# Hand-scheduled five-engine kernel for conditioned attention plus LoRA and mixture-of-experts layers, pipelined over the batch

A Trainium2 kernel in raw Bass, reviewed for correctness before it was run.

## The reference

~~~python
import numpy as np
import jax
import jax.numpy as jnp
def _softmax(x, axis=-1):
    return jax.nn.softmax(x, axis=axis)
def _gelu(x):
    return jax.nn.gelu(x, approximate=True)
def _silu(x):
    return jax.nn.silu(x)
def _sigmoid(x):
    return jax.nn.sigmoid(x)
def _layernorm(x, axis=-1, eps=1e-05):
    m = jnp.mean(x, axis=axis, keepdims=True)
    v = jnp.var(x, axis=axis, keepdims=True)
    return (x - m) / jnp.sqrt(v + eps)
def _scatter_add(tgt, idx, src, axis=0):
    return tgt.at[idx].add(src)
def _segment_sum(src, seg, n):
    return jax.ops.segment_sum(src, seg, n)
kernel_name = 'mk_adaln_attn_ffn_d1_seqx_r8_3f3c92'
def setup_inputs(seed: int=0):
    np.random.seed(seed)
    _w = jnp.asarray
    def _rec_inputs():
        import jax
        import jax.numpy as jnp
        _rk = jax.random.key(seed)
        x = -0.000125 + 0.9999 * jax.random.normal(jax.random.fold_in(_rk, 1), (8, 128, 512), jnp.float32)
        _lenS = 128 - jax.random.randint(jax.random.fold_in(_rk, 7), (8,), 0, max(1, 128 // 4) + 1, jnp.int32)
        _lenS2 = 128 - jax.random.randint(jax.random.fold_in(_rk, 8), (8,), 0, max(1, 128 // 4) + 1, jnp.int32)
        itok_B_3_7 = jax.random.randint(jax.random.fold_in(_rk, 11), (8,), 3, 8, jnp.int32)
        itok_B_0_2 = jax.random.randint(jax.random.fold_in(_rk, 12), (8,), 0, 3, jnp.int32)
        return (x, itok_B_3_7, itok_B_0_2)
    x, itok_B_3_7, itok_B_0_2 = _rec_inputs()
    def _L0_cond_setup():
        import jax, jax.numpy as jnp
        import numpy as np
        MAX_LORAS, OUT, IN = (8, 512, 512)
        B, S = (4, 256)
        key = jax.random.key(seed)
        k1, k2, k3 = jax.random.split(key, 3)
        x = jax.random.normal(k1, (B, S, IN), dtype=jnp.float32)
        weight = jax.random.normal(k2, (MAX_LORAS, OUT, IN), dtype=jnp.float32) * 0.02
        adapter_ids = jax.random.randint(k3, (B,), 0, MAX_LORAS, dtype=jnp.int32)
        return {'x': x, 'weight': weight, 'adapter_ids': adapter_ids}
    _L0_cond_all = _L0_cond_setup()
    _L0_cond_in = {k: v for k, v in _L0_cond_all.items() if k in ('weight',)}
    del _L0_cond_all
    def _L0_attn_setup():
        import jax, jax.numpy as jnp
        import numpy as np
        D_IN = 512
        D_OUT = 512
        HEADS = 32
        KV_GROUPS = 8
        HEAD_DIM = D_OUT // HEADS
        GROUP_SIZE = HEADS // KV_GROUPS
        CONTEXT_LEN = 512
        ROPE_BASE = 10000.0
        BATCH, TOKENS = (1, 256)
        def _rope_tables(context_length, head_dim, theta_base):
            inv_freq = 1.0 / theta_base ** (np.arange(0, head_dim, 2)[:head_dim // 2].astype(np.float32) / head_dim)
            pos = np.arange(context_length, dtype=np.float32)
            angles = pos[:, None] * inv_freq[None, :]
            angles = np.concatenate([angles, angles], axis=1)
            return (jnp.asarray(np.cos(angles), jnp.float32), jnp.asarray(np.sin(angles), jnp.float32))
        def _apply_rope(x, cos, sin):
            hd = x.shape[-1]
            x1, x2 = (x[..., :hd // 2], x[..., hd // 2:])
            rotated = jnp.concatenate([-x2, x1], axis=-1)
            return x * cos + rotated * sin
        key = jax.random.key(seed)
        kx, kq, kk, kv, ko = jax.random.split(key, 5)
        s = 0.02
        x = jax.random.normal(kx, (BATCH, TOKENS, D_IN), jnp.float32)
        Wq = jax.random.normal(kq, (D_IN, D_OUT), jnp.float32) * s
        Wk = jax.random.normal(kk, (D_IN, KV_GROUPS * HEAD_DIM), jnp.float32) * s
        Wv = jax.random.normal(kv, (D_IN, KV_GROUPS * HEAD_DIM), jnp.float32) * s
        Wo = jax.random.normal(ko, (D_OUT, D_OUT), jnp.float32) * s
        cos, sin = _rope_tables(CONTEXT_LEN, HEAD_DIM, ROPE_BASE)
        return {'x': x, 'Wq': Wq, 'Wk': Wk, 'Wv': Wv, 'Wo': Wo, 'cos': cos, 'sin': sin}
    _L0_attn_all = _L0_attn_setup()
    _L0_attn_in = {k: v for k, v in _L0_attn_all.items() if k in ('Wq', 'Wk', 'Wv', 'Wo', 'cos', 'sin')}
    del _L0_attn_all
    def _L0_cond2_setup():
        import jax, jax.numpy as jnp
        import numpy as np
        B, S, D_IN, D_OUT = (4, 256, 512, 512)
        R, NUM_LABELERS = (32, 5)
        LORA_SCALING = 16 / 32
        key = jax.random.key(seed)
        k1, k2, k3, k4, k5 = jax.random.split(key, 5)
        x = jax.random.normal(k1, (B, S, D_IN), dtype=jnp.float32)
        labeler_index = jax.random.randint(k2, (B,), 0, NUM_LABELERS, dtype=jnp.int64)
        W = jax.random.normal(k3, (D_OUT, D_IN), dtype=jnp.float32) * 0.02
        lora_A = jax.random.normal(k4, (NUM_LABELERS, D_IN, R), dtype=jnp.float32) * 0.02
        lora_B_w = jax.random.normal(k5, (D_OUT, R), dtype=jnp.float32) * 0.02
        return {'x': x, 'labeler_index': labeler_index, 'W': W, 'lora_A': lora_A, 'lora_B_w': lora_B_w}
    _L0_cond2_all = _L0_cond2_setup()
    _L0_cond2_in = {k: v for k, v in _L0_cond2_all.items() if k in ('W', 'lora_A', 'lora_B_w')}
    del _L0_cond2_all
    def _L0_ffn_setup():
        import jax, jax.numpy as jnp
        import numpy as np
        NUM_EXPERTS = 8
        TOP_K = 2
        RANK = 16
        LORA_ALPHA = 32
        SCALING = LORA_ALPHA / RANK
        key = jax.random.key(seed)
        ks = jax.random.split(key, 6)
        B, S, D_IN, D_OUT = (4, 256, 512, 512)
        x = jax.random.normal(ks[0], (B, S, D_IN), dtype=jnp.float32)
        W_base = jax.random.normal(ks[1], (D_OUT, D_IN), dtype=jnp.float32) * 0.02
        b_base = jax.random.normal(ks[2], (D_OUT,), dtype=jnp.float32) * 0.02
        W_router = jax.random.normal(ks[3], (NUM_EXPERTS, D_IN), dtype=jnp.float32) * 0.02
        A = jax.random.normal(ks[4], (NUM_EXPERTS, RANK, D_IN), dtype=jnp.float32) * 0.02
        Bm = jax.random.normal(ks[5], (D_OUT, RANK), dtype=jnp.float32) * 0.02
        Bm = jnp.broadcast_to(Bm, (NUM_EXPERTS, D_OUT, RANK)) * jnp.arange(1, NUM_EXPERTS + 1, dtype=jnp.float32)[:, None, None] * 0.2
        return {'x': x, 'W_base': W_base, 'b_base': b_base, 'W_router': W_router, 'A': A, 'B': Bm}
    _L0_ffn_all = _L0_ffn_setup()
    _L0_ffn_in = {k: v for k, v in _L0_ffn_all.items() if k in ('W_base', 'b_base', 'W_router', 'A', 'B')}
    del _L0_ffn_all
    return {'x': x, 'itok_B_3_7': itok_B_3_7, 'itok_B_0_2': itok_B_0_2, 'L0_cond_weight': _L0_cond_in['weight'], 'L0_attn_Wq': _L0_attn_in['Wq'], 'L0_attn_Wk': _L0_attn_in['Wk'], 'L0_attn_Wv': _L0_attn_in['Wv'], 'L0_attn_Wo': _L0_attn_in['Wo'], 'L0_attn_cos': _L0_attn_in['cos'], 'L0_attn_sin': _L0_attn_in['sin'], 'L0_cond2_W': _L0_cond2_in['W'], 'L0_cond2_lora_A': _L0_cond2_in['lora_A'], 'L0_cond2_lora_B_w': _L0_cond2_in['lora_B_w'], 'L0_ffn_W_base': _L0_ffn_in['W_base'], 'L0_ffn_b_base': _L0_ffn_in['b_base'], 'L0_ffn_W_router': _L0_ffn_in['W_router'], 'L0_ffn_A': _L0_ffn_in['A'], 'L0_ffn_B': _L0_ffn_in['B']}
def reference(x, itok_B_3_7, itok_B_0_2, L0_cond_weight, L0_attn_Wq, L0_attn_Wk, L0_attn_Wv, L0_attn_Wo, L0_attn_cos, L0_attn_sin, L0_cond2_W, L0_cond2_lora_A, L0_cond2_lora_B_w, L0_ffn_W_base, L0_ffn_b_base, L0_ffn_W_router, L0_ffn_A, L0_ffn_B):
    import jax
    import jax.numpy as jnp
    def _L0_cond_ref(x, weight, adapter_ids):
        import jax, jax.numpy as jnp
        import numpy as np
        MAX_LORAS, OUT, IN = (8, 512, 512)
        B, S = (4, 256)
        w = weight[adapter_ids]
        return jnp.einsum('bsi,boi->bso', x, w)
    def _L0_attn_ref(x, Wq, Wk, Wv, Wo, cos, sin):
        import jax, jax.numpy as jnp
        import numpy as np
        D_IN = 512
        D_OUT = 512
        HEADS = 32
        KV_GROUPS = 8
        HEAD_DIM = D_OUT // HEADS
        GROUP_SIZE = HEADS // KV_GROUPS
        CONTEXT_LEN = 512
        ROPE_BASE = 10000.0
        BATCH, TOKENS = (1, 256)
        def _rope_tables(context_length, head_dim, theta_base):
            inv_freq = 1.0 / theta_base ** (np.arange(0, head_dim, 2)[:head_dim // 2].astype(np.float32) / head_dim)
            pos = np.arange(context_length, dtype=np.float32)
            angles = pos[:, None] * inv_freq[None, :]
            angles = np.concatenate([angles, angles], axis=1)
            return (jnp.asarray(np.cos(angles), jnp.float32), jnp.asarray(np.sin(angles), jnp.float32))
        def _apply_rope(x, cos, sin):
            hd = x.shape[-1]
            x1, x2 = (x[..., :hd // 2], x[..., hd // 2:])
            rotated = jnp.concatenate([-x2, x1], axis=-1)
            return x * cos + rotated * sin
        B, T, _ = x.shape
        q = (x @ Wq).reshape(B, T, HEADS, HEAD_DIM).transpose(0, 2, 1, 3)
        k = (x @ Wk).reshape(B, T, KV_GROUPS, HEAD_DIM).transpose(0, 2, 1, 3)
        v = (x @ Wv).reshape(B, T, KV_GROUPS, HEAD_DIM).transpose(0, 2, 1, 3)
        cos_t, sin_t = (cos[:T], sin[:T])
        q = _apply_rope(q, cos_t, sin_t)
        k = _apply_rope(k, cos_t, sin_t)
        qg = q.reshape(B, KV_GROUPS, GROUP_SIZE, T, HEAD_DIM)
        scores = jnp.einsum('bgptd,bgsd->bgpts', qg, k)
        causal = jnp.triu(jnp.ones((T, T), bool), k=1)
        scores = jnp.where(causal, -jnp.inf, scores)
        weights = jax.nn.softmax(scores / jnp.sqrt(jnp.float32(HEAD_DIM)), axis=-1)
        ctx = jnp.einsum('bgpts,bgsd->bgptd', weights, v)
        ctx = ctx.reshape(B, HEADS, T, HEAD_DIM).transpose(0, 2, 1, 3).reshape(B, T, D_OUT)
        return ctx @ Wo
    def _L0_cond2_ref(x, labeler_index, W, lora_A, lora_B_w):
        import jax, jax.numpy as jnp
        import numpy as np
        B, S, D_IN, D_OUT = (4, 256, 512, 512)
        R, NUM_LABELERS = (32, 5)
        LORA_SCALING = 16 / 32
        base = jnp.einsum('bsi,oi->bso', x, W)
        labelers_A = lora_A[labeler_index]
        low = jnp.einsum('bsi,bir->bsr', x, labelers_A)
        delta = jnp.einsum('bsr,or->bso', low, lora_B_w) * LORA_SCALING
        return base + delta
    def _L0_ffn_ref(x, W_base, b_base, W_router, A, B):
        import jax, jax.numpy as jnp
        import numpy as np
        NUM_EXPERTS = 8
        TOP_K = 2
        RANK = 16
        LORA_ALPHA = 32
        SCALING = LORA_ALPHA / RANK
        bs, seq, d_in = x.shape
        T = bs * seq
        xf = x.reshape(T, d_in)
        base = xf @ W_base.T + b_base
        logits = xf @ W_router.T
        rw, sel = jax.lax.top_k(logits, TOP_K)
        rw = jax.nn.softmax(rw, axis=-1)
        onehot = jax.nn.one_hot(sel, NUM_EXPERTS, dtype=rw.dtype)
        w = jnp.einsum('tk,tke->te', rw, onehot)
        h = jnp.einsum('td,erd->ter', xf, A)
        lora = jnp.einsum('ter,te,eor->to', h, w, B) * SCALING
        return (base + lora).reshape(bs, seq, -1)
    x = x + _L0_attn_ref(_L0_cond_ref(x, L0_cond_weight, itok_B_3_7), L0_attn_Wq, L0_attn_Wk, L0_attn_Wv, L0_attn_Wo, L0_attn_cos, L0_attn_sin)
    x = x + _L0_ffn_ref(_L0_cond2_ref(x, itok_B_0_2, L0_cond2_W, L0_cond2_lora_A, L0_cond2_lora_B_w), L0_ffn_W_base, L0_ffn_b_base, L0_ffn_W_router, L0_ffn_A, L0_ffn_B)
    return x
_drawn_inputs = setup_inputs
def setup_inputs(seed=0):
    import zlib
    import numpy as np
    out = dict(_drawn_inputs(seed))
    spreads = {}
    factors = {'L0_cond_weight': 2.94,
     'L0_attn_Wq': 8.0,
     'L0_attn_Wk': 8.0,
     'L0_attn_Wv': 2.905,
     'L0_attn_Wo': 2.96,
     'L0_attn_cos': 8.0,
     'L0_attn_sin': 8.0,
     'L0_cond2_lora_A': 4.674,
     'L0_cond2_lora_B_w': 4.578,
     'L0_ffn_b_base': 2.905,
     'L0_ffn_W_router': 2.757}
    for name, (base, spread) in spreads.items():
        noise = np.random.default_rng([zlib.crc32(name.encode()), seed]).standard_normal(out[name].shape)
        drawn = base * np.exp(spread * noise) if base else spread * noise
        out[name] = jnp.asarray(drawn.astype(out[name].dtype))
    for name, factor in factors.items():
        out[name] = (out[name] * factor).astype(out[name].dtype)
    return out
~~~

## The kernel

A first version; none has passed the check yet.

The kernel runs the whole block for eight sequences on one core. Each trip overlaps the projection of the next sequence, the attention of the current one and the feed-forward part of the previous one. Dense products use float32r high and low halves in three matmuls, to stay near fp32 accuracy. All engines are ordered by hand-counted semaphores, with the first and last trips peeled off a register loop. Some SBUF is shared (`spare`, `rope_a`) so that the weights common to all sequences stay resident.

~~~python
from contextlib import ExitStack
import concourse.bass as bass
from concourse import mybir
ALU = mybir.AluOpType
ACT = mybir.ActivationFunctionType
AX_X = mybir.AxisListType.X
F32 = mybir.dt.float32
F32R = mybir.dt.float32r
BF16 = mybir.dt.bfloat16
U32 = mybir.dt.uint32
I32 = mybir.dt.int32
P = 128
MASKED = -3.0e38
def build_program(nc, x, x_t, cond_ids, lora_ids, cond_w_t, w_q, w_kv, w_o, cos, sin, w2_t, lora_a, lora_b_t,
                  base_t, base_bias, router_t, experts_a_t, experts_b, out):
    BATCH, T, D = x.shape
    assert T == P
    KT = D // P
    HD = cos.shape[1]
    KV = w_kv.shape[1] // 2
    GROUPS = KV // HD
    PER = D // KV
    HEADS = GROUPS * PER
    PAIRS = GROUPS // 2
    assert KV == P and 2 * HD == 32
    CHUNKS = 2 * PER
    EXPERTS = router_t.shape[1]
    RANK = experts_a_t.shape[1] // EXPERTS
    LR = lora_a.shape[2]
    GATES = EXPERTS + EXPERTS * RANK
    NCOND, NLORA = cond_w_t.shape[0], lora_a.shape[0]
    QK = D + KV
    QKV = D + 2 * KV
    FFN = GATES + D
    SCORE_SCALE = float(HD) ** -0.5
    LORA_SCALE = 16 / 32
    MOE_SCALE = 32 / 16
    with ExitStack() as ctx:
        def sb(name, shape, dt=F32):
            return ctx.enter_context(nc.sbuf_tensor(name, shape, dt))
        def sem(name):
            return ctx.enter_context(nc.semaphore(name))
        class Pair:
            def __init__(self, name, shape):
                self.hi, self.lo = sb(name + "_hi", shape, F32R), sb(name + "_lo", shape, F32R)
        bank = [ctx.enter_context(nc.psum_tensor(f"bank{i}", [P, 512], F32)) for i in range(8)]
        scores_ps = bank[0:2]
        probs_t_ps = bank[2:4]
        ctx_ps = bank[4]
        x_ps = bank[5]
        y_ps = bank[6]
        z_ps = bank[7]
        qkv_w = Pair("qkv_w", [P, KT, QKV])
        o_w = Pair("o_w", [P, KT, D])
        w2 = Pair("w2", [P, KT, D])
        ffn_w = Pair("ffn_w", [P, KT, FFN])
        lora_b = Pair("lora_b", [P, D])
        moe_b = Pair("moe_b", [P, D])
        stage_a = sb("stage_a", [P, KT * QKV])
        stage_b = sb("stage_b", [P, KT * D])
        spare = sb("spare", [P, 2, D])
        stage_c = spare
        cond_raw = sb("cond_raw", [P, KT, D])
        cond_w = Pair("cond_w", [P, KT, D])
        a_raw = sb("a_raw", [P, KT, LR])
        lora_aw = Pair("lora_aw", [P, KT, P])
        bias_row = sb("bias_row", [P, D])
        ids = sb("ids", [1, 2 * BATCH], I32)
        ident = sb("ident", [P, P])
        ident_bf = sb("ident_bf", [P, P], BF16)
        causal = sb("causal", [P, 4, P], BF16)
        own_group = sb("own_group", [P, GROUPS])
        rope_cos = sb("rope_cos", [P, HD])
        rope_sin = sb("rope_sin", [P, HD])
        expert_no = sb("expert_no", [P, EXPERTS])
        xt_raw = sb("xt_raw", [P, KT, P])
        xt = Pair("xt", [P, KT, P])
        x_nat = sb("x_nat", [P, D])
        turn = sb("turn", [P, D])
        c_t = Pair("c_t", [P, KT, P])
        rope_a = sb("rope_a", [P, QK])
        rope_b = sb("rope_b", [P, QK])
        qk = sb("qk", [P, QK])
        q_t = Pair("q_t", [P, PER, P])
        k_t = Pair("k_t", [P, P])
        k_diag = Pair("k_diag", [P, GROUPS, P])
        v_pad = [sb(f"v_pad{e}", [P, PAIRS, 2, HD]) for e in range(2)]
        neg_max = sb("neg_max", [P, HEADS])
        sums = sb("sums", [P, HEADS])
        inv_sum = sb("inv_sum", [P, HEADS])
        probs = [sb(f"probs{i}", [P, PAIRS, P]) for i in range(2)]
        probs_t = [sb(f"probs_t{i}", [P, PAIRS, P]) for i in range(2)]
        inv_wide, ctx_n = spare[:, 0, :], spare[:, 1, :]
        inv_t = rope_a[:, 0:D]
        ctx_t = Pair("ctx_t", [P, PER, P])
        x1 = sb("x1", [P, D])
        x1_bias = sb("x1_bias", [P, D])
        x1_t = Pair("x1_t", [P, KT, P])
        low_t = Pair("low_t", [P, P])
        c2_t = Pair("c2_t", [P, KT, P])
        logits = sb("logits", [P, EXPERTS])
        top = sb("top", [P, 8])
        top_at = sb("top_at", [P, 8], U32)
        top_no = sb("top_no", [P, 2])
        neg_top = sb("neg_top", [P, 1])
        top_less = sb("top_less", [P, 2])
        top_exp = sb("top_exp", [P, 2])
        top_sum = sb("top_sum", [P, 1])
        top_inv = sb("top_inv", [P, 1])
        top_w = sb("top_w", [P, 2])
        pick = sb("pick", [P, 2, EXPERTS])
        gate = sb("gate", [P, EXPERTS])
        hidden = sb("hidden", [P, EXPERTS * RANK])
        hidden_t = Pair("hidden_t", [P, P])
        out_sb = sb("out_sb", [P, D])
        ids_in, tables_in, bias_in = sem("ids_in"), sem("tables_in"), sem("bias_in")
        cond_in, xt_in, x_in, a_in = sem("cond_in"), sem("xt_in"), sem("x_in"), sem("a_in")
        qkv_in, o_in, w2_in, ffn_in, b_in = sem("qkv_in"), sem("o_in"), sem("w2_in"), sem("ffn_in"), sem("b_in")
        out_free = sem("out_free")
        zeroed, tables_made, sin_signed = sem("zeroed"), sem("tables_made"), sem("sin_signed")
        qkv_hi, o_hi, w2_hi, ffn_hi, b_hi = sem("qkv_hi"), sem("o_hi"), sem("w2_hi"), sem("ffn_hi"), sem("b_hi")
        qkv_lo, o_lo, w2_lo, ffn_lo, b_lo = sem("qkv_lo"), sem("o_lo"), sem("w2_lo"), sem("ffn_lo"), sem("b_lo")
        cond_hi, cond_lo, xt_hi, xt_lo = sem("cond_hi"), sem("cond_lo"), sem("xt_hi"), sem("xt_lo")
        a_hi, a_lo = sem("a_hi"), sem("a_lo")
        c_done, c_copied, ct_done, ct_hi, ct_lo = (sem("c_done"), sem("c_copied"), sem("ct_done"), sem("ct_hi"),
                                                   sem("ct_lo"))
        qkv_done, rope_mul, v_ready, qk_ready = sem("qkv_done"), sem("rope_mul"), sem("v_ready"), sem("qk_ready")
        kt_done, qt_done, kt_hi, kt_lo = sem("kt_done"), sem("qt_done"), sem("kt_hi"), sem("kt_lo")
        kd_hi, kd_lo, qt_hi, qt_lo = sem("kd_hi"), sem("kd_lo"), sem("qt_hi"), sem("qt_lo")
        scored, maxed, exped, pt_done = sem("scored"), sem("maxed"), sem("exped"), sem("pt_done")
        pt_even, pt_odd, ctx_done = sem("pt_even"), sem("pt_odd"), sem("ctx_done")
        inverted, inv_ready, inv_t_done, inv_t_ready = (sem("inverted"), sem("inv_ready"), sem("inv_t_done"),
                                                        sem("inv_t_ready"))
        ctx_normed, ctx_hi, ctx_lo = sem("ctx_normed"), sem("ctx_hi"), sem("ctx_lo")
        attn_done, x1_ready, x1b_ready = sem("attn_done"), sem("x1_ready"), sem("x1b_ready")
        x1t_done, x1t_hi, x1t_lo = sem("x1t_done"), sem("x1t_hi"), sem("x1t_lo")
        low_done, low_hi, low_lo = sem("low_done"), sem("low_hi"), sem("low_lo")
        c2_done, c2_copied, c2t_done, c2t_hi, c2t_lo = (sem("c2_done"), sem("c2_copied"), sem("c2t_done"),
                                                        sem("c2t_hi"), sem("c2t_lo"))
        gates_done, gating, top_exped, hidden_ready = (sem("gates_done"), sem("gating"), sem("top_exped"),
                                                       sem("hidden_ready"))
        ht_done, ht_hi, ht_lo, ffn_done, out_ready = (sem("ht_done"), sem("ht_hi"), sem("ht_lo"), sem("ffn_done"),
                                                      sem("out_ready"))
        f32 = lambda ap: ap.bitcast(F32)
        flat = lambda t: t[:, :, :].rearrange("p a b -> p (a b)")
        def iterations(eng, iteration):
            iteration(-1, front=True, attend=False, back=False)
            iteration(0, front=True, attend=True, back=False)
            with eng.Fori(1, BATCH - 1) as t:
                iteration(t, front=True, attend=True, back=True)
            iteration(BATCH - 1, front=False, attend=True, back=True)
            iteration(BATCH, front=False, attend=False, back=True)
        block = ctx.enter_context(nc.Block())
        @block.sync
        def _(sp):
            def load_cond(f, n):
                sp.dma_start(cond_raw[:, :, :], cond_w_t[bass.ds(n, 1), :, :].rearrange("a (k p) o -> p (a k) o", p=P)
                             ).then_inc(cond_in, 16)
                sp.dma_start(xt_raw[:, :, :], x_t[bass.ds(f, 1), :, :].rearrange("a (k p) s -> p (a k) s", p=P)
                             ).then_inc(xt_in, 16)
            def iteration(t, front, attend, back):
                f, r = t + 1, t - 1
                if front:
                    n = sp.value_load(ids[0:1, bass.ds(f, 1)], min_val=0, max_val=NCOND - 1)
                    if attend:
                        sp.wait_ge(cond_lo, KT * f)
                        sp.wait_ge(xt_lo, f)
                        sp.wait_ge(ids_in, 32)
                    load_cond(f, n)
                if not attend and front:
                    stage_qkv = stage_a[:, :].rearrange("p (k n) -> p k n", k=KT)
                    sp.dma_start(stage_qkv[:, :, 0:D], w_q.rearrange("(k p) n -> p k n", p=P)).then_inc(qkv_in, 16)
                    sp.dma_start(stage_qkv[:, :, D:QKV], w_kv.rearrange("(k p) n -> p k n", p=P)).then_inc(qkv_in, 16)
                    sp.dma_start(rope_cos[:, :], cos[0:P, :]).then_inc(tables_in, 16)
                    sp.dma_start(rope_sin[:, :], sin[0:P, :]).then_inc(tables_in, 16)
                if attend and not back:
                    stage_3 = stage_b[:, :].rearrange("p (k n) -> p k n", k=KT)
                    sp.dma_start(stage_3, w_o.rearrange("(k p) n -> p k n", p=P)).then_inc(o_in, 16)
                    sp.dma_start(bias_row[:, :], base_bias.partition_broadcast(P)).then_inc(bias_in, 16)
                    sp.dma_start(stage_c[0:LR, 0, :], lora_b_t).then_inc(b_in, 16)
                    sp.dma_start(stage_c[:, 1, :], experts_b).then_inc(b_in, 16)
                    sp.wait_ge(qkv_lo, 1)
                    stage_ffn = stage_a[:, 0:KT * FFN].rearrange("p (k n) -> p k n", k=KT)
                    for src, at in ((router_t, 0), (experts_a_t, EXPERTS), (base_t, GATES)):
                        sp.dma_start(stage_ffn[:, :, at:at + src.shape[1]], src.rearrange("(k p) n -> p k n", p=P)
                                     ).then_inc(ffn_in, 16)
                    sp.wait_ge(o_lo, 1)
                    sp.dma_start(stage_3, w2_t.rearrange("(k p) n -> p k n", p=P)).then_inc(w2_in, 16)
                if attend:
                    n = sp.value_load(ids[0:1, bass.ds(t + BATCH, 1)], min_val=0, max_val=NLORA - 1)
                    if back:
                        sp.wait_ge(x1_ready, t)
                        sp.wait_ge(a_lo, t)
                        sp.wait_ge(ids_in, 32)
                    sp.dma_start(x_nat[:, :], x[bass.ds(t, 1), :, :].rearrange("a s d -> s (a d)")).then_inc(x_in, 16)
                    sp.dma_start(a_raw[:, :, :], lora_a[bass.ds(n, 1), :, :].rearrange("a (k p) r -> p (a k) r", p=P)
                                 ).then_inc(a_in, 16)
                if back:
                    sp.wait_ge(out_ready, r + 1)
                    sp.wait_ge(ids_in, 32)
                    sp.dma_start(out[bass.ds(r, 1), :, :].rearrange("a s d -> s (a d)"), out_sb[:, :]
                                 ).then_inc(out_free, 16)
            sp.dma_start(ids[0:1, 0:BATCH], cond_ids.rearrange("(a n) -> a n", a=1)).then_inc(ids_in, 16)
            sp.dma_start(ids[0:1, BATCH:2 * BATCH], lora_ids.rearrange("(a n) -> a n", a=1)).then_inc(ids_in, 16)
            sp.wait_ge(ids_in, 32)
            iterations(sp, iteration)
            sp.wait_ge(out_free, 16 * (BATCH + 1))
        @block.gpsimd
        def _(pool):
            def subtract(pair, raw, hi_at=slice(None)):
                return pool.tensor_tensor(pair.lo, raw, f32(pair.hi), ALU.subtract)
            def tables():
                pool.memset(ident[:, :], 0.0).then_inc(zeroed, 1)
                pool.memset(ident_bf[:, :], 0.0).then_inc(zeroed, 1)
                pool.memset(causal[:, :, :], 0.0).then_inc(zeroed, 1)
                pool.memset(own_group[:, :], 1.0).then_inc(zeroed, 1)
                for e in range(2):
                    pool.memset(v_pad[e][:, :, :, :], 0.0).then_inc(zeroed, 1)
                for half in (lora_b.hi, lora_b.lo):
                    pool.memset(half[:, :].bitcast(F32), 0.0).then_inc(zeroed, 1)
                for half in (lora_aw.hi, lora_aw.lo):
                    pool.memset(half[:, :, :].bitcast(F32), 0.0).then_inc(zeroed, 1)
                pool.iota(expert_no[:, :], [[1, EXPERTS]], base=0, channel_multiplier=0,
                          allow_small_or_imprecise_dtypes=True).then_inc(zeroed, 1)
                pool.memset(out_sb[:, :], 0.0).then_inc(out_free, 16)
                pool.wait_ge(zeroed, 4)
                for tile in (ident, ident_bf):
                    pool.affine_select(out=tile[:, :], in_=tile[:, :], compare_op=ALU.not_equal, fill=1.0, base=0,
                                       pattern=[[-1, P]], channel_multiplier=1).then_inc(tables_made, 1)
                pool.affine_select(out=causal[:, :, :], in_=causal[:, :, :], compare_op=ALU.is_ge, fill=MASKED,
                                   base=0, pattern=[[0, 4], [-1, P]], channel_multiplier=1).then_inc(tables_made, 1)
                grp = own_group[:, :].rearrange("p (e j) -> p e j", e=2)
                pool.affine_select(out=grp, in_=grp, compare_op=ALU.is_ge, fill=0.0, base=0,
                                   pattern=[[-HD, 2], [-2 * HD, PAIRS]], channel_multiplier=1
                                   ).then_inc(tables_made, 1)
                pool.wait_ge(tables_made, 4)
                pool.affine_select(out=grp, in_=grp, compare_op=ALU.is_ge, fill=0.0, base=HD - 1,
                                   pattern=[[HD, 2], [2 * HD, PAIRS]], channel_multiplier=-1
                                   ).then_inc(tables_made, 1)
            def split_cond(f, guard):
                pool.wait_ge(xt_hi, f + 1)
                pool.tensor_tensor(xt.lo[:, :, :], xt_raw[:, :, :], f32(xt.hi[:, :, :]), ALU.subtract
                                   ).then_inc(xt_lo, 1)
                for k in range(KT):
                    pool.wait_ge(cond_hi, KT * f + k + 1)
                    pool.tensor_tensor(cond_w.lo[:, k, :], cond_raw[:, k, :], f32(cond_w.hi[:, k, :]), ALU.subtract
                                       ).then_inc(cond_lo, 1)
            def iteration(t, front, attend, back):
                f, r = t + 1, t - 1
                if attend:
                    pool.wait_ge(kt_lo, t + 1)
                    pool.tensor_tensor(k_diag.lo[:, :, :],
                                       f32(k_t.lo[:, :]).unsqueeze(1).broadcast_to([P, GROUPS, P]),
                                       own_group[:, :].unsqueeze(2).broadcast_to([P, GROUPS, P]), ALU.mult
                                       ).then_inc(kd_lo, 1)
                if back:
                    pool.wait_ge(a_hi, r + 1)
                    pool.tensor_tensor(lora_aw.lo[:, :, 0:LR], a_raw[:, :, :], f32(lora_aw.hi[:, :, 0:LR]),
                                       ALU.subtract).then_inc(a_lo, 1)
                    pool.wait_ge(bias_in, 16)
                    pool.wait_ge(x1_ready, r + 1)
                    pool.tensor_tensor(x1_bias[:, :], x1[:, :], bias_row[:, :], ALU.add).then_inc(x1b_ready, 1)
                if front:
                    split_cond(f, attend)
                    pool.wait_ge(rope_mul, f + 1)
                    pool.tensor_tensor(qk[:, :], rope_a[:, :], rope_b[:, :], ALU.add).then_inc(qk_ready, 1)
            tables()
            iterations(pool, iteration)
        @block.scalar
        def _(act):
            def copy(out, in_, scale=1.0):
                return nc.scalar.activation(out, in_, ACT.Copy, scale=scale)
            def exp_chunk(t, c):
                act.wait_ge(maxed, CHUNKS * t + c + 1)
                if c >= 2:
                    act.wait_ge(pt_done, CHUNKS * t + c - 1)
                p, e = c // 2, c % 2
                for j in range(PAIRS):
                    h = p * GROUPS + 2 * j + e
                    last = nc.scalar.activation(probs[c % 2][:, j, :], scores_ps[c % 2][:, j * P:(j + 1) * P],
                                                ACT.Exp, bias=neg_max[:, h:h + 1], accum_out=sums[:, h:h + 1])
                last.then_inc(exped, 1)
            def evacuate_odd(t, c):
                act.wait_ge(pt_done, CHUNKS * t + c + 1)
                if c >= 2:
                    act.wait_ge(ctx_done, CHUNKS * t + c - 1)
                copy(probs_t[1][:, :, :], probs_t_ps[1][:, :]).then_inc(pt_odd, 1)
            def iteration(t, front, attend, back):
                f, r = t + 1, t - 1
                if attend:
                    act.wait_ge(kt_done, t + 1)
                    if back:
                        act.wait_ge(kd_lo, t)
                    copy(k_t.hi[:, :], y_ps[:, 0:P]).then_inc(kt_hi, 1)
                if back:
                    act.wait_ge(inv_t_done, r + 1)
                    copy(inv_t, probs_t_ps[0][:, :]).then_inc(inv_t_ready, 1)
                if attend:
                    act.wait_ge(qt_done, t + 1)
                    copy(flat(q_t.hi), x_ps[:, :], SCORE_SCALE).then_inc(qt_hi, 1)
                if back:
                    act.wait_ge(a_in, 16 * (r + 1))
                    copy(lora_aw.hi[:, :, 0:LR], a_raw[:, :, :]).then_inc(a_hi, 1)
                    act.wait_ge(inv_ready, r + 1)
                def slot(c):
                    if attend:
                        exp_chunk(t, c)
                        if c >= 2 and c % 2 == 0:
                            evacuate_odd(t, c - 1)
                    if c == 0 and front:
                        act.wait_ge(xt_in, 16 * (f + 1))
                        if attend:
                            act.wait_ge(c_done, f)
                        copy(flat(xt.hi), flat(xt_raw)).then_inc(xt_hi, 1)
                    if c < KT and front:
                        act.wait_ge(cond_in, 16 * (f + 1))
                        copy(cond_w.hi[:, c, :], cond_raw[:, c, :]).then_inc(cond_hi, 1)
                    if c == 3 and not attend and front:
                        act.wait_ge(qkv_in, 32)
                        copy(flat(qkv_w.hi), stage_a[:, :]).then_inc(qkv_hi, 1)
                    if c == 3 and attend and not back:
                        act.wait_ge(o_in, 16)
                        copy(flat(o_w.hi), stage_b[:, :]).then_inc(o_hi, 1)
                    if c == 4 and attend and not back:
                        act.wait_ge(ffn_in, 48)
                        copy(flat(ffn_w.hi), stage_a[:, 0:KT * FFN]).then_inc(ffn_hi, 1)
                    if c == 6 and attend and not back:
                        act.wait_ge(w2_in, 16)
                        copy(flat(w2.hi), stage_b[:, :]).then_inc(w2_hi, 1)
                        act.wait_ge(b_in, 32)
                        act.wait_ge(zeroed, 11)
                        copy(lora_b.hi[0:LR, :], stage_c[0:LR, 0, :]).then_inc(b_hi, 1)
                        copy(moe_b.hi[:, :], stage_c[:, 1, :]).then_inc(b_hi, 1)
                    if c == 1 and back:
                        act.wait_ge(x1t_done, r + 1)
                        copy(flat(x1_t.hi), x_ps[:, :]).then_inc(x1t_hi, 1)
                    if c == 2 and back:
                        act.wait_ge(low_done, r + 1)
                        copy(low_t.hi[:, :], y_ps[:, 0:P], LORA_SCALE).then_inc(low_hi, 1)
                    if c == 3 and back:
                        act.wait_ge(c2_done, r + 1)
                        copy(turn[:, :], z_ps[:, :]).then_inc(c2_copied, 1)
                    if c == 4 and back:
                        act.wait_ge(c2t_done, r + 1)
                        copy(flat(c2_t.hi), x_ps[:, :]).then_inc(c2t_hi, 1)
                    if c == 6 and front:
                        act.wait_ge(c_done, f + 1)
                        copy(turn[:, :], y_ps[:, :]).then_inc(c_copied, 1)
                    if c == 7 and back:
                        act.wait_ge(gating, 6 * r + 4)
                        nc.scalar.activation(top_exp[:, :], top_less[:, :], ACT.Exp).then_inc(top_exped, 1)
                    if c == 7 and front:
                        act.wait_ge(ct_done, f + 1)
                        copy(flat(c_t.hi), y_ps[:, :]).then_inc(ct_hi, 1)
                for c in range(CHUNKS):
                    slot(c)
                if back:
                    act.wait_ge(ht_done, r + 1)
                    copy(hidden_t.hi[:, :], scores_ps[0][:, 0:P]).then_inc(ht_hi, 1)
                if attend:
                    evacuate_odd(t, CHUNKS - 1)
            iterations(act, iteration)
        @block.vector
        def _(dve):
            def low_of(pair_lo, value, pair_hi):
                return nc.vector.tensor_tensor(pair_lo, value, f32(pair_hi), ALU.subtract)
            def max_chunk(t, c):
                dve.wait_ge(scored, CHUNKS * t + c + 1)
                p, e = c // 2, c % 2
                heads = neg_max[:, p * GROUPS:(p + 1) * GROUPS].rearrange("q (j e) -> q e j", e=2)[:, e, :]
                nc.vector.tensor_reduce(heads, scores_ps[c % 2][:, :].rearrange("q (j s) -> q j s", s=P), AX_X,
                                        ALU.max, negate=True).then_inc(maxed, 1)
            def evacuate_even(t, c):
                dve.wait_ge(pt_done, CHUNKS * t + c + 1)
                if c >= 2:
                    dve.wait_ge(ctx_done, CHUNKS * t + c - 1)
                nc.vector.tensor_copy(flat(probs_t[0]), probs_t_ps[0][:, :]).then_inc(pt_even, 1)
            def rotate(f, again):
                dve.wait_ge(qkv_done, f + 1)
                if again:
                    dve.wait_ge(qk_ready, f)
                half = HD // 2
                for src, a, n in ((x_ps, 0, HEADS), (y_ps, D, GROUPS)):
                    head = lambda tile, at: tile[:, at:at + n * HD].rearrange("s (h d) -> s h d", d=HD)
                    tab = lambda tile, lo, w: tile[:, lo:lo + w].unsqueeze(1).broadcast_to([P, n, w])
                    nc.vector.tensor_tensor(head(rope_a, a), head(src, 0), tab(rope_cos, 0, HD), ALU.mult)
                    for to, frm in ((0, half), (half, 0)):
                        last = nc.vector.tensor_tensor(head(rope_b, a)[:, :, to:to + half],
                                                       head(src, 0)[:, :, frm:frm + half],
                                                       tab(rope_sin, to, half), ALU.mult)
                last.then_inc(rope_mul, 1)
                if again:
                    dve.wait_ge(ctx_done, CHUNKS * f)
                else:
                    dve.wait_ge(zeroed, 11)
                v = y_ps[:, KV:2 * KV].rearrange("s (j e d) -> s j e d", e=2, d=HD)
                for e in range(2):
                    nc.vector.tensor_copy(v_pad[e][:, :, e, :], v[:, :, e, :]).then_inc(v_ready, 1)
            def invert(r):
                dve.wait_ge(exped, CHUNKS * (r + 1))
                nc.vector.reciprocal(inv_sum[:, :], sums[:, :]).then_inc(inverted, 1)
                dve.wait_ge(inverted, r + 1)
                nc.vector.tensor_copy(inv_wide.rearrange("s (h d) -> s h d", d=HD),
                                      inv_sum[:, :].unsqueeze(2).broadcast_to([P, HEADS, HD])).then_inc(inv_ready, 1)
            def spread_k(t):
                dve.wait_ge(kt_done, t + 1)
                dve.wait_ge(kt_hi, t + 1)
                nc.vector.tensor_tensor(k_t.lo[:, :], y_ps[:, 0:P], f32(k_t.hi[:, :]), ALU.subtract
                                        ).then_inc(kt_lo, 1)
                nc.vector.tensor_tensor(k_diag.hi[:, :, :], y_ps[:, 0:P].unsqueeze(1).broadcast_to([P, GROUPS, P]),
                                        own_group[:, :].unsqueeze(2).broadcast_to([P, GROUPS, P]), ALU.mult
                                        ).then_inc(kd_hi, 1)
            def normalise(r):
                dve.wait_ge(inv_t_ready, r + 1)
                dve.wait_ge(ctx_done, CHUNKS * (r + 1))
                nc.vector.tensor_tensor(ctx_n, ctx_ps[:, :], inv_t, ALU.mult).then_inc(ctx_normed, 1)
                dve.wait_ge(ctx_normed, r + 1)
                nc.vector.tensor_copy(flat(ctx_t.hi), ctx_n).then_inc(ctx_hi, 1)
                dve.wait_ge(ctx_hi, r + 1)
                low_of(flat(ctx_t.lo), ctx_n, flat(ctx_t.hi)).then_inc(ctx_lo, 1)
            def choose_experts(r):
                dve.wait_ge(gates_done, r + 1)
                nc.vector.tensor_copy(logits[:, :], x_ps[:, 0:EXPERTS]).then_inc(gating, 1)
                dve.wait_ge(gating, 6 * r + 1)
                nc.vector.tensor_reduce(neg_top[:, :], logits[:, :], AX_X, ALU.max, negate=True).then_inc(gating, 1)
                nc.vector.max(top[:, :], logits[:, :]).then_inc(gating, 1)
                dve.wait_ge(gating, 6 * r + 3)
                nc.vector.tensor_scalar(top_less[:, :], top[:, 0:2], neg_top[:, 0:1], None, ALU.add
                                        ).then_inc(gating, 1)
                nc.vector.max_index(top_at[:, :], top[:, :], logits[:, :]).then_inc(gating, 1)
                dve.wait_ge(gating, 6 * r + 5)
                nc.vector.tensor_copy(top_no[:, :], top_at[:, 0:2]).then_inc(gating, 1)
            def gate_hidden(r):
                n = 6 * r
                dve.wait_ge(top_exped, r + 1)
                nc.vector.tensor_reduce(top_sum[:, :], top_exp[:, :], AX_X, ALU.add).then_inc(hidden_ready, 1)
                dve.wait_ge(hidden_ready, n + 1)
                nc.vector.reciprocal(top_inv[:, :], top_sum[:, :]).then_inc(hidden_ready, 1)
                dve.wait_ge(hidden_ready, n + 2)
                nc.vector.tensor_scalar(top_w[:, :], top_exp[:, :], top_inv[:, 0:1], MOE_SCALE, ALU.mult, ALU.mult
                                        ).then_inc(hidden_ready, 1)
                dve.wait_ge(hidden_ready, n + 3)
                dve.wait_ge(gating, 6 * r + 6)
                for i in range(2):
                    last = nc.vector.tensor_scalar(pick[:, i, :], expert_no[:, :], top_no[:, i:i + 1],
                                                   top_w[:, i:i + 1], ALU.is_equal, ALU.mult)
                last.then_inc(hidden_ready, 1)
                dve.wait_ge(hidden_ready, n + 4)
                nc.vector.tensor_tensor(gate[:, :], pick[:, 0, :], pick[:, 1, :], ALU.add).then_inc(hidden_ready, 1)
                dve.wait_ge(hidden_ready, n + 5)
                nc.vector.tensor_tensor(hidden[:, :].rearrange("s (e n) -> s e n", n=RANK),
                                        x_ps[:, EXPERTS:GATES].rearrange("s (e n) -> s e n", n=RANK),
                                        gate[:, :].unsqueeze(2).broadcast_to([P, EXPERTS, RANK]), ALU.mult
                                        ).then_inc(hidden_ready, 1)
            def iteration(t, front, attend, back):
                f, r = t + 1, t - 1
                if attend and not back:
                    dve.wait_ge(tables_made, 5)
                if back:
                    invert(r)
                if attend:
                    spread_k(t)
                if back:
                    normalise(r)
                if attend:
                    dve.wait_ge(qt_hi, t + 1)
                    nc.vector.scalar_tensor_tensor(flat(q_t.lo), x_ps[:, :], SCORE_SCALE, f32(flat(q_t.hi)), ALU.mult,
                                                   ALU.subtract).then_inc(qt_lo, 1)
                if back:
                    dve.wait_ge(attn_done, r + 1)
                    dve.wait_ge(x_in, 16 * (r + 1))
                    nc.vector.tensor_tensor(x1[:, :], probs_t_ps[1][:, :], x_nat[:, :], ALU.add).then_inc(x1_ready, 1)
                def slot(c):
                    if attend:
                        max_chunk(t, c)
                        if c >= 1 and c % 2 == 1:
                            evacuate_even(t, c - 1)
                    if c == 3 and not attend and front:
                        dve.wait_ge(tables_in, 32)
                        nc.vector.tensor_scalar(rope_sin[:, 0:HD // 2], rope_sin[:, 0:HD // 2], -1.0, None, ALU.mult
                                                ).then_inc(sin_signed, 1)
                        dve.wait_ge(qkv_hi, 1)
                        low_of(flat(qkv_w.lo), stage_a[:, :], flat(qkv_w.hi)).then_inc(qkv_lo, 1)
                    if c == 4 and attend and not back:
                        dve.wait_ge(o_hi, 1)
                        low_of(flat(o_w.lo), stage_b[:, :], flat(o_w.hi)).then_inc(o_lo, 1)
                    if c == 5 and attend and not back:
                        dve.wait_ge(ffn_hi, 1)
                        low_of(flat(ffn_w.lo), stage_a[:, 0:KT * FFN], flat(ffn_w.hi)).then_inc(ffn_lo, 1)
                    if c == 7 and attend and not back:
                        dve.wait_ge(w2_hi, 1)
                        low_of(flat(w2.lo), stage_b[:, :], flat(w2.hi)).then_inc(w2_lo, 1)
                        dve.wait_ge(b_hi, 2)
                        low_of(lora_b.lo[0:LR, :], stage_c[0:LR, 0, :], lora_b.hi[0:LR, :]).then_inc(b_lo, 1)
                        low_of(moe_b.lo[:, :], stage_c[:, 1, :], moe_b.hi[:, :]).then_inc(b_lo, 1)
                    if c == 1 and back:
                        dve.wait_ge(x1t_hi, r + 1)
                        low_of(flat(x1_t.lo), x_ps[:, :], flat(x1_t.hi)).then_inc(x1t_lo, 1)
                    if c == 2 and back:
                        dve.wait_ge(low_hi, r + 1)
                        nc.vector.scalar_tensor_tensor(low_t.lo[:, :], y_ps[:, 0:P], LORA_SCALE, f32(low_t.hi[:, :]),
                                                       ALU.mult, ALU.subtract).then_inc(low_lo, 1)
                    if c == 4 and back:
                        dve.wait_ge(c2t_hi, r + 1)
                        low_of(flat(c2_t.lo), x_ps[:, :], flat(c2_t.hi)).then_inc(c2t_lo, 1)
                    if c == 6 and back:
                        choose_experts(r)
                    if c == 7:
                        if back:
                            gate_hidden(r)
                        if front:
                            dve.wait_ge(ct_hi, f + 1)
                            low_of(flat(c_t.lo), y_ps[:, :], flat(c_t.hi)).then_inc(ct_lo, 1)
                for c in range(CHUNKS):
                    slot(c)
                if back:
                    dve.wait_ge(ht_hi, r + 1)
                    low_of(hidden_t.lo[:, :], scores_ps[0][:, 0:P], hidden_t.hi[:, :]).then_inc(ht_lo, 1)
                if front:
                    if not attend and front:
                        dve.wait_ge(sin_signed, 1)
                    rotate(f, attend)
                if back:
                    dve.wait_ge(ffn_done, r + 1)
                    dve.wait_ge(x1b_ready, r + 1)
                    dve.wait_ge(out_free, 16 * (r + 1))
                    nc.vector.tensor_tensor(out_sb[:, :], z_ps[:, :], x1_bias[:, :], ALU.add).then_inc(out_ready, 1)
            iterations(dve, iteration)
        @block.tensor
        def _(pe):
            def product(out, lhs, rhs, first, last):
                for n, (a, b) in enumerate((("hi", "hi"), ("lo", "hi"), ("hi", "lo"))):
                    mm = nc.tensor.matmul(out, lhs(a), rhs(b), start=first and n == 0, stop=last and n == 2)
                return mm
            half = lambda pair, name: pair.hi if name == "hi" else pair.lo
            def over_k(out, lhs_pair, rhs_pair, cols, last=True):
                for k in range(KT):
                    mm = product(out, lambda h: half(lhs_pair, h)[:, k, :], lambda h: half(rhs_pair, h)[:, k, cols],
                                 k == 0, last and k == KT - 1)
                return mm
            def transposes(out, tile):
                for k in range(KT):
                    mm = nc.tensor.transpose(out[:, k * P:(k + 1) * P], tile[:, k * P:(k + 1) * P], ident[:, :])
                return mm
            def score_chunk(t, c):
                p, e = c // 2, c % 2
                if c == 0:
                    pe.wait_ge(kd_hi, t + 1)
                    pe.wait_ge(kd_lo, t + 1)
                    pe.wait_ge(qt_hi, t + 1)
                    pe.wait_ge(qt_lo, t + 1)
                if c >= 2:
                    pe.wait_ge(exped, CHUNKS * t + c - 1)
                out = scores_ps[c % 2][:, :]
                product(out, lambda h: half(q_t, h)[:, p, :],
                        lambda h: half(k_diag, h)[:, e * PAIRS:(e + 1) * PAIRS, :], True, False)
                nc.tensor.matmul(out, ident_bf[:, :], causal[:, :, :], start=False, stop=True).then_inc(scored, 1)
            def transpose_probs(t, c):
                pe.wait_ge(exped, CHUNKS * t + c + 1)
                if c >= 2:
                    pe.wait_ge(pt_odd if c % 2 else pt_even, PER * t + c // 2)
                for j in range(PAIRS):
                    mm = nc.tensor.transpose(probs_t_ps[c % 2][:, j * P:(j + 1) * P], probs[c % 2][:, j, :],
                                             ident[:, :])
                mm.then_inc(pt_done, 1)
            def context_chunk(t, c):
                p, e = c // 2, c % 2
                if c == 0:
                    pe.wait_ge(v_ready, 2 * (t + 1))
                pe.wait_ge(pt_odd if c % 2 else pt_even, PER * t + c // 2 + 1)
                for j in range(PAIRS):
                    mm = nc.tensor.matmul(ctx_ps[2 * HD * j:2 * HD * (j + 1), p * P:(p + 1) * P],
                                          v_pad[e][:, j, :, :], probs_t[c % 2][:, j, :], start=(e == 0),
                                          stop=(e == 1))
                mm.then_inc(ctx_done, 1)
            def iteration(t, front, attend, back):
                f, r = t + 1, t - 1
                if attend and not back:
                    pe.wait_ge(tables_made, 5)
                if back:
                    pe.wait_ge(inv_ready, r + 1)
                    pe.wait_ge(pt_even, PER * (r + 1))
                    transposes(probs_t_ps[0], inv_wide).then_inc(inv_t_done, 1)
                if attend:
                    pe.wait_ge(qk_ready, t + 1)
                    pe.wait_ge(v_ready, 2 * (t + 1))
                    nc.tensor.transpose(y_ps[:, 0:P], qk[:, D:QK], ident[:, :]).then_inc(kt_done, 1)
                    transposes(x_ps, qk).then_inc(qt_done, 1)
                if back:
                    pe.wait_ge(o_lo, 1)
                    pe.wait_ge(ctx_hi, r + 1)
                    pe.wait_ge(ctx_lo, r + 1)
                    pe.wait_ge(pt_odd, PER * (r + 1))
                    over_k(probs_t_ps[1][:, :], ctx_t, o_w, slice(0, D)).then_inc(attn_done, 1)
                def slot(c):
                    if attend:
                        score_chunk(t, c)
                    if c == 1 and back:
                        pe.wait_ge(x1_ready, r + 1)
                        transposes(x_ps, x1).then_inc(x1t_done, 1)
                    if c == 2 and back:
                        pe.wait_ge(x1t_hi, r + 1)
                        pe.wait_ge(x1t_lo, r + 1)
                        pe.wait_ge(a_hi, r + 1)
                        pe.wait_ge(a_lo, r + 1)
                        over_k(y_ps[:, 0:P], lora_aw, x1_t, slice(0, P)).then_inc(low_done, 1)
                        pe.wait_ge(w2_lo, 1)
                        over_k(z_ps[:, :], x1_t, w2, slice(0, D), last=False)
                    if c == 3 and back:
                        pe.wait_ge(b_lo, 2)
                        pe.wait_ge(low_hi, r + 1)
                        pe.wait_ge(low_lo, r + 1)
                        product(z_ps[:, :], lambda h: half(low_t, h)[:, :], lambda h: half(lora_b, h)[:, :], False,
                                True).then_inc(c2_done, 1)
                    if c == 4 and back:
                        pe.wait_ge(c2_copied, r + 1)
                        transposes(x_ps, turn).then_inc(c2t_done, 1)
                    if c == 5 and front:
                        pe.wait_ge(xt_hi, f + 1)
                        pe.wait_ge(xt_lo, f + 1)
                        pe.wait_ge(cond_hi, KT * (f + 1))
                        pe.wait_ge(cond_lo, KT * (f + 1))
                        over_k(y_ps[:, :], xt, cond_w, slice(0, D)).then_inc(c_done, 1)
                    if c == 6 and back:
                        pe.wait_ge(ffn_lo, 1)
                        pe.wait_ge(c2t_hi, r + 1)
                        pe.wait_ge(c2t_lo, r + 1)
                        over_k(x_ps[:, 0:GATES], c2_t, ffn_w, slice(0, GATES)).then_inc(gates_done, 1)
                        over_k(z_ps[:, :], c2_t, ffn_w, slice(GATES, FFN), last=False)
                    if c == 7 and front:
                        pe.wait_ge(c_copied, f + 1)
                        if not attend and front:
                            pe.wait_ge(tables_made, 5)
                        transposes(y_ps, turn).then_inc(ct_done, 1)
                    if attend and c >= 1:
                        transpose_probs(t, c - 1)
                    if attend and c >= 2:
                        context_chunk(t, c - 2)
                for c in range(CHUNKS):
                    slot(c)
                if front:
                    if not attend and front:
                        pe.wait_ge(qkv_lo, 1)
                    pe.wait_ge(ct_hi, f + 1)
                    pe.wait_ge(ct_lo, f + 1)
                    if back:
                        pe.wait_ge(hidden_ready, 6 * (r + 1))
                    over_k(x_ps[:, :], c_t, qkv_w, slice(0, D))
                    over_k(y_ps[:, 0:2 * KV], c_t, qkv_w, slice(D, QKV)).then_inc(qkv_done, 1)
                if back:
                    pe.wait_ge(hidden_ready, 6 * (r + 1))
                    nc.tensor.transpose(scores_ps[0][:, 0:P], hidden[:, :], ident[:, :]).then_inc(ht_done, 1)
                if attend:
                    transpose_probs(t, CHUNKS - 1)
                    context_chunk(t, CHUNKS - 2)
                    context_chunk(t, CHUNKS - 1)
                if back:
                    pe.wait_ge(ht_hi, r + 1)
                    pe.wait_ge(ht_lo, r + 1)
                    product(z_ps[:, :], lambda h: half(hidden_t, h)[:, :], lambda h: half(moe_b, h)[:, :], False,
                            True).then_inc(ffn_done, 1)
            iterations(pe, iteration)
def kernel(x, itok_B_3_7, itok_B_0_2, L0_cond_weight, L0_attn_Wq, L0_attn_Wk, L0_attn_Wv, L0_attn_Wo, L0_attn_cos,
           L0_attn_sin, L0_cond2_W, L0_cond2_lora_A, L0_cond2_lora_B_w, L0_ffn_W_base, L0_ffn_b_base,
           L0_ffn_W_router, L0_ffn_A, L0_ffn_B):
    import numpy as np
    import concourse.bacc as bacc
    from concourse.bass_utils import run_bass_kernel_spmd
    lay = np.ascontiguousarray
    a = {k: np.asarray(v) for k, v in locals().items() if k[0] in "xiL"}
    D = a["x"].shape[2]
    HD = a["L0_attn_cos"].shape[1]
    KV = a["L0_attn_Wk"].shape[1]
    GROUPS, PER = KV // HD, D // KV
    experts, _, rank = a["L0_ffn_B"].shape
    arrays = {
        "x": lay(a["x"]),
        "x_t": lay(a["x"].transpose(0, 2, 1)),
        "cond_ids": lay(a["itok_B_3_7"]),
        "lora_ids": lay(a["itok_B_0_2"]),
        "cond_w_t": lay(a["L0_cond_weight"].transpose(0, 2, 1)),
        "w_q": lay(a["L0_attn_Wq"].reshape(D, GROUPS, PER, HD).transpose(0, 2, 1, 3).reshape(D, D)),
        "w_kv": lay(np.concatenate([a["L0_attn_Wk"], a["L0_attn_Wv"]], axis=1)),
        "w_o": lay(a["L0_attn_Wo"].reshape(GROUPS, PER, HD, D).transpose(1, 0, 2, 3).reshape(D, D)),
        "cos": lay(a["L0_attn_cos"]),
        "sin": lay(a["L0_attn_sin"]),
        "w2_t": lay(a["L0_cond2_W"].T),
        "lora_a": lay(a["L0_cond2_lora_A"]),
        "lora_b_t": lay(a["L0_cond2_lora_B_w"].T),
        "base_t": lay(a["L0_ffn_W_base"].T),
        "base_bias": lay(a["L0_ffn_b_base"]),
        "router_t": lay(a["L0_ffn_W_router"].T),
        "experts_a_t": lay(a["L0_ffn_A"].reshape(experts * rank, D).T),
        "experts_b": lay(a["L0_ffn_B"].transpose(0, 2, 1).reshape(experts * rank, D)),
    }
    nc = bacc.Bacc("TRN2", target_bir_lowering=False, num_devices=1)
    aps = {n: nc.dram_tensor(n, v.shape, mybir.dt.from_np(v.dtype), kind="ExternalInput").ap()
           for n, v in arrays.items()}
    out = nc.dram_tensor("out", a["x"].shape, F32, kind="ExternalOutput").ap()
    build_program(nc, **aps, out=out)
    r = run_bass_kernel_spmd(nc, [arrays], core_ids=[0])
    return r.results[0]["out"]
~~~

## The check

The check is the build for the chip, then a run in the instruction-level simulator with its race detector on. The run must end, and the outputs must be finite and agree with the reference within bounds. The ways it can end:

A. it passes
B. a data race: two accesses to the same memory (SBUF, PSUM or DRAM) that nothing orders, a PSUM bank conflict among them
C. a semaphore race: a wait that different increments can meet, or an increment or clear that is not ordered with a wait and can change what the wait sees
D. deadlock or hang: instructions wait on each other for ever, whether the build finds the cycle, the simulator stops, or the run times out
E. NaN or inf turns up in an output or on the way
F. wrong values: finite, but they differ from the reference by more than the check allows
G. a read of memory that was never written or still holds another tile's data, or an access out of bounds
H. the build refuses the kernel: no space, an operand or instruction that the hardware rules do not allow, or a check of the builder such as low-precision accumulation
I. the chip stops the program with an error

## The review, before the run

**Trip counts.** The calls are t = -1, 0, 1..6, 7, 8, so front, attend and back each run eight times.
- `zeroed` gets 11 increments, and the widest wait is 11. `tables_made` gets 5.
- `cond_lo` grows by 4 per front and is awaited at `KT * f`. `gating` and `hidden_ready` grow by 6 per back, matching `6 * r + k`.
- `out_free` gets 16 from the `out_sb` memset and 8 × 16 from stores, which meets the last wait of 144. Store r follows `out_ready`, so no other increment can meet DVE's `16 * (r + 1)`.

**PSUM banks.**
- `y_ps`: K/V is released by `qk_ready` and `v_ready`, and transposed K by `kd_hi`. The low-rank product is released by `low_hi`/`low_lo`, c by `c_copied`, and c transposed by `ct_hi`/`ct_lo`. ACT and DVE are serialised by `kt_hi`, `low_hi` and `ct_hi`.
- `x_ps`: released in turn by `qk_ready`, `qt_lo`, `x1t_lo`, `c2t_lo` and `hidden_ready`.
- `probs_t_ps[0]`: `transpose_probs(t, 0)` has no wait on `inv_t_ready`. It waits on `exped`, and ACT copies `inv_t` before that exp.
- `probs_t_ps[1]`: PE waits for `x1_ready` in slot 1 and rewrites the bank in slot 2.
- `scores_ps[0]`: the transpose of `hidden` follows the wait for chunk 6's exp. `ht_lo` precedes the next trip's scores.
- `z_ps`: the output add precedes DVE's next `spread_k` (`kd_hi`), or `x1_ready` on the last trip.
- Only z and ctx hold accumulation groups across slots. No other `start=True` falls in the same bank and quadrant while either is open.

**Reused SBUF.**
- `inv_t` lies in `rope_a`. ACT writes it after `kt_done`, hence after Pool's `qk_ready`. DVE rewrites it only after `normalise`.
- `spare` carries weights in trip 0. ACT's reads finish before `b_hi`, DVE's own reads come next, and `invert` first runs in trip 1.
- `sums` is guarded by ACT's `inv_ready` wait. `k_t.lo` is guarded by `kd_lo`, passed on through `kt_hi`. `probs` chunks 0 and 1 are covered by the previous `evacuate_odd(t, 7)`.
- Pool reads its own `own_group` after `kt_lo`, and DVE waited for `tables_made` 5 before that.

**Progress.** At the end of a trip PE issues `ht_done`, then chunks 6 and 7, then waits for `ht_hi`/`ht_lo`. ACT signals `ht_hi` before its last evacuation, and DVE signals `ht_lo` before it waits for `ctx_done`. SP waits for `o_lo` only after issuing the loads for slots 3 and 4. No cycle was found.

**Layout and values.** Column (e, j) of `own_group` selects group 2j+e, matching the head index, `v_pad` and both weight permutations. Rope signs, the 0.25, 0.5 and 2.0 scales and the expert order agree with the reference. The bf16 mask at -3.0e38 is finite and every row keeps its diagonal. Padding in `lora_aw`, `lora_b` and `v_pad` is zeroed before use. Scores reach about 1500, so single-pass rounding would matter. With hi and lo halves the error should be near 1e-3 in the exponent.

**Space.** The tensors total about 210,460 bytes per partition. The SBUF page of the Trainium skill gives about 208 KiB usable, or 212,992 bytes. The margin is small but positive. PSUM uses exactly eight banks.

**Least trusted.** Builder rules deserve the least trust.
- `copy(probs_t[1][:, :, :], probs_t_ps[1][:, :])` pairs a 3-D output with a 2-D input, while the even path uses `flat`. Element counts agree at 512. The score matmuls mix ranks in the same way.
- Float32r tiles are zeroed through an F32 bitcast.
- `out_free` mixes a compute increment of 16 with DMA increments. The DMA page of the Trainium skill advises a dedicated semaphore that is 0 at first DMA use. The arithmetic still holds.

None of these is shown to be refused.

Chances: A 57%, B 6%, C 4%, D 4%, E 1%, F 8%, G 2%, H 17%, I 1%.

Forecast: A

## The result

The version passed the check.

## Why

The run built, raised no race, ended and matched. No earlier try and no run with a part left out is shown, so every slip below is not run.

**inv_t and probs_t_ps[0].** PE fills this bank with `transposes(probs_t_ps[0], inv_wide)` and later rewrites it in `transpose_probs(t, 0)`, which never waits on `inv_t_ready`. ACT's program order closes the gap. `copy(inv_t, probs_t_ps[0][:, :])` stands before the slots, and the rewrite waits at `pe.wait_ge(exped, CHUNKS * t + c + 1)`, which that later exp raises. PE's wait on `ctx_hi` before its slots covers it too, since DVE's `normalise` waits on `inv_t_ready` first. With the copy placed after slot 0, a trip with attend would deadlock: ACT's exp of chunk 0 waits on `maxed`, which DVE raises for that chunk after `normalise`.

**V columns of y_ps.** `rope_mul` is raised before the two copies into `v_pad`, so `qk_ready` does not show that V has left the bank. `pe.wait_ge(v_ready, 2 * (t + 1))` before the K transpose does. Without it, in trip 0 PE writes and DVE reads one bank with nothing between them; in later trips PE's wait on `inv_ready`, which DVE raises after those copies, orders them as well.

**rope_a.** ACT puts `inv_t` there only after `kt_done`, hence after Pool's add has read it. DVE rewrites it in `rotate`, after its own `normalise`. In the last call, which has no attend, Pool's last add is already behind: PE needed its `qk_ready` at t = 7.

**ctx_ps.** `start=(e == 0)` opens a group that the next chunk closes, and p moves on only then. All e = 0 chunks first would leave four groups open in one bank and quadrant. Each later start would then clear the written-bits of the earlier groups, and their second halves would overwrite instead of add.

**Counts.** Pool's `zeroed` increments are 4 + 2 + 2 + 2 + 1 = 11, as `zeroed, 11` needs. `out_free` holds 16 from the memset plus 16 per store, ending at 144 = `16 * (BATCH + 1)`. Store r follows `out_ready`, so DVE's wait for `16 * (r + 1)` can be met only by the memset and the r earlier stores. Without the memset's 16, DVE's first output add would wait for a store that itself waits for that add.

**Mask.** `ident_bf` times `causal` multiplies each masked entry by zeros as well. `MASKED = -3.0e38` is finite in bf16, so those products are zero. With minus infinity they would be NaN.

**Space.** Plain tile sizes sum to 210,284 bytes per partition, against the review's limit of 212,992. Separate tiles for `inv_wide` and `ctx_n` would add 4,096 and pass that limit. Sharing `spare` is safe because `invert` first runs in trip 1, its wait on `inverted` before it writes `inv_wide` covers DVE's own trip-0 reads, and `b_hi` orders ACT's reads.

**Not settled.** The result gives no error size, so the margin of the hi/lo scheme is unknown, and so is whether a single pass would have failed. It also does not show which waits are redundant.

## On a chip

No chip run is shown. The DMA page of the Trainium skill asks for a dedicated semaphore that is 0 at first DMA use, while `out_free` already holds 16 from a Pool memset; the pass leaves open whether that matters on silicon. Nothing shown settles whether ACT and DVE round to float32r alike there, which the code relies on when it pairs DVE's `k_diag.hi` with a low half taken from ACT's `k_t.hi`.

## The review in hindsight

The forecast was right. What decided it was following PSUM banks through their rewrites and naming the waits that release them, including the indirect case: "ACT copies `inv_t` before that exp". Several semaphore totals were worked out for all eight trips, and the last call was covered for `z_ps`, though not for `inv_t`, where that call has no `kt_done` wait.

Most of the doubt went to builder rules: the mixed ranks, the F32 bitcast of float32r tiles and the extra increment on `out_free`. The build took all of them, and the review had rightly said that nothing showed a refusal.

One numerical step was loose. "Scores reach about 1500" gives the typical spread as though it were the extreme. With the input factors, c has a deviation near 1.33, and q and k near 38 after the enlarged rope tables. A scaled score therefore has a deviation near 1,480, and the largest lie several times higher. The exponent error "near 1e-3" rests on that figure and was not derived for the extremes. This did not change the outcome.

## What to carry to other kernels

In a hand-synchronised pipeline, list every rewrite of each PSUM bank and shared SBUF tile, and name the wait that releases it. Where no direct wait exists, look for a later compute instruction of the reading engine (not a nop or a DMA) whose increment the writer awaits. Check that a signal is raised after the last read of the bank, not merely after the first consumer. Repeat the count for peeled first and last trips, and keep accumulation groups in one bank and quadrant closed before the next start.
